# A change to a kernel

A Trainium2 kernel in raw Bass. Each change is traced through the code before it is run; then its result is given, and at the end why.

## The inputs

From the reference program:

~~~python
kernel_name = 'mk_perceiver_d2_seqx_r2_5f44da'
~~~

The reference program's inputs, by name, type and shape:

~~~text
x: float32 [1, 256, 512]
ctx_1024: float32 [1, 25088, 512]
L0_xattn_W: float32 [512, 1024]
L0_xattn_b: float32 [512]
L0_attn_Wqkv: float32 [1536, 512]
L0_attn_bqkv: float32 [1536]
L0_attn_Wo: float32 [512, 512]
L0_attn_bo: float32 [512]
L0_ffn_gate_w: float32 [16, 512]
L0_ffn_gate_bias: float32 [16]
L0_ffn_w1: float32 [16, 384, 512]
L0_ffn_w2: float32 [16, 512, 384]
L0_ffn_w3: float32 [16, 384, 512]
L0_ffn_ws1: float32 [384, 512]
L0_ffn_ws2: float32 [512, 384]
L0_ffn_ws3: float32 [384, 512]
L1_xattn_Wq: float32 [512, 512]
L1_xattn_bq: float32 [512]
L1_xattn_Wk: float32 [512, 512]
L1_xattn_bk: float32 [512]
L1_xattn_Wv: float32 [512, 512]
L1_xattn_bv: float32 [512]
L1_xattn_Wo: float32 [512, 512]
L1_xattn_bo: float32 [512]
L1_attn_w_qkv: float32 [512, 1536]
L1_attn_b_qkv: float32 [1536]
L1_attn_w_o: float32 [512, 512]
L1_attn_b_o: float32 [512]
L1_ffn_gate_w: float32 [512, 8]
L1_ffn_gate_b: float32 [8]
L1_ffn_w1: float32 [8, 512, 2048]
L1_ffn_b1: float32 [8, 2048]
L1_ffn_w2: float32 [8, 2048, 512]
L1_ffn_b2: float32 [8, 512]
L1_ffn_ln_g: float32 [512]
L1_ffn_ln_b: float32 [512]
~~~

## The kernel

This version passes the check below. Parts that the changes do not touch are left out, as marked.

~~~python
from contextlib import ExitStack
import numpy as np
import concourse.bass as bass
from concourse import mybir
P = 128
F32 = mybir.dt.float32
F32R = mybir.dt.float32r
ALU = mybir.AluOpType
ACT = mybir.ActivationFunctionType
AX = mybir.AxisListType
D = 512
NC = 4
NCTX = 25088
GT = 256
NG = NCTX // GT
NT = NCTX // P
NCH = 4 * NT
NST = (NG - 2) // 3
NPAIR = NG // 2
H = 16
SCALE = float(1.0 / np.sqrt(np.float32(32.0)))
NEG = -1.0e30
C_L0Q, C_L0K, C_L1XQ, C_L1XK, C_L1AQ, C_L1AK = 0, 4, 8, 12, 16, 20
R_L0X, R_L0V, R_L0O, R_XV, R_XO, R_AV, R_AO = range(7)
BSLOT = [0, 1, 2, 3, 0, 1, 2]
NPC = 32
LATE_V = {
    763: [(128, 0)], 765: [(128, 1)], 767: [(128, 2)], 769: [(129, 0), (129, 1)], 771: [(129, 2)],
    773: [(130, 0), (130, 1)], 775: [(130, 2)], 777: [(131, 0), (131, 1)], 779: [(131, 2)],
}
TURN_BANK = (4, 5, 0, 1)
TURN_ACT = (0, 1, 9, 11, 13, 15)
MIX = 4
RING = 6
# ... lines 35 to 41 stand in the diff
wkv_hi wv_lo wk_pool sums first_hi early_hi early_lo early_mm early_out p1_mm x_bias mean_rhs mean_mm x_mean
bq_scaled qk_mm qk_out av_mm av_out x_abias sc_mm sc_max sc_exp sc_rcp scaled turn_mm turn_dve turn_act amix_mm amix_out ao_mm x_attn
f0_xs f0_xs_act f0_hi f0_lo f0_plo f0_up f0_silu f0_mul f0_hhi f0_hlo f0_dn f0_acc gate_mm gate_sig gate_comb
ctx_hi ctx_lo kp_mm k_hi k_lo kr_out kr_hi kr_lo q_mm q_out q_split vp_mm v_out s_mm s_max s_exp s_rcp vs mix_mm ot_dve ot_act xo_mm x_xo x_xbias
f1_xs f1_xs_act f1_hi f1_lo f1_plo f1_up f1_gelu f1_hhi f1_hlo f1_dn f1_acc g1_mm g1_sub g1_exp g1_comb g1_turn g1_pt b2_mm b2_out f1_half x_lnb y_out
""".split()
class Tally:
    def __init__(self, sem):
        self.sem, self.n = sem, 0
    def up(self, by=1):
        self.n += by
        return by
class Waits:
    def __init__(self, e, sems):
        self.e, self.sems, self.passed = e, sems, {}
    def wait_ge(self, name, value):
# ... lines 58 to 67 stand in the diff
    return [2 * q + j for q in range(NST) for j in range(2) if (3 * q + 2) // 2 == n]
def v_tile(n):
    return 6 * (n // 4) + n % 4
def v_count(t):
    return 4 * (t // 6) + t % 6 + 1 if t % 6 < 4 else 0
def due_k(k):
    return (k // 8 + 2, (k % 8) // 2) if k % 2 == 0 and k // 8 + 2 < NG else None
def due_v(k):
    if k in LATE_V:
        return LATE_V[k]
    n = (k + 14) // 6
    return [(n, (k + 14) % 6 // 2)] if k % 2 and n < 128 else []
def turned_by(u, n):
    if n in TURN_ACT:
        return "turn_act", len(TURN_ACT) * u + TURN_ACT.index(n) + 1
    return "turn_dve", (16 - len(TURN_ACT)) * u + sum(m not in TURN_ACT for m in range(n + 1))
def lo0(x, m):
    return ("f0_plo", m + 1) if x == 0 and m < 2 else ("f0_lo", 3 * x + m - 1)
def lo1(n, h):
    return ("f1_plo", 2 * h + 2) if n == 0 else ("f1_lo", 4 * (n - 1) + 2 * h + 2)
def build(nc, a):
    ctx = ExitStack()
    with ctx:
        def sb(name, shape, dt=F32, over=None):
            return (over or ctx).enter_context(nc.sbuf_tensor(name, shape, dt))
        X = sb("X", [P, 2, D])
        XT = sb("XT", [P, NC, 256])
        BI = sb("BI", [P, 4, D])
        BC = sb("BC", [P, 24])
        ident = sb("ident", [P, P])
        mask0 = sb("mask0", [P, 384])
        mask1 = sb("mask1", [P, 256])
        lt = sb("lt", [P, 256])
        st = sb("st", [P, 2, 6])
        mv = sb("mv", [P, 2, 2])
        rstd = sb("rstd", [P, 2])
        half = sb("half", [P, 2])
        bq = sb("bq", [P, 2, NC])
        small = sb("small", [P, 1024])
        PB = ctx.enter_context(nc.psum_tensor("PB", [P, 8, 512], F32))
        vscr = nc.dram_tensor("v_scr", (2 * NST, P, D), F32, kind="Internal").ap()
        def bank(b, o=0, n=512):
            return PB[:, b, o:o + n]
        kv_life, ffn_life, life = ExitStack(), ExitStack(), ExitStack()
        WKV = sb("WKV", [P, 4, NC, D], F32R, kv_life)
        RAW = sb("RAW", [P, 3, NC * GT], over=kv_life)
        WF = sb("WF", [P, 2, 3, 1536], over=ffn_life)
        W0 = sb("W0", [P, 4096], over=life)
        AR = sb("AR", [P, 12288], over=life)
        early = ExitStack()
        CS = sb("CS", [P, 4, 2, NC, GT], F32R, early)
        early.close()
        WA = sb("WA", [P, 8192], over=life)
        life.close()
        life = ExitStack()
        WS = sb("WS", [P, 2, 3, 2, 1536], F32R, life)
        XS = sb("XS", [P, 2, NC, 256], F32R, life)
        HS = sb("HS", [P, 2, 3, 2, 256], F32R, life)
        HF = sb("HF", [P, 2, 3, 256], over=life)
        life.close()
        ffn_life.close()
        life = ExitStack()
        CTX = sb("CTX", [P, 3, 2, NC, GT], F32R, life)
        KHL = sb("KHL", [P, 2, 2, NC, GT], F32R, life)
        STK = sb("STK", [P, 2, 4, NC, GT], F32R, life)
        QS = sb("QS", [P, 4, NC, 256], F32R, life)
        V = sb("V", [P, 4, D], over=life)
        KR = sb("KR", [P, 2, GT], over=life)
        VS = sb("VS", [P, RING, P], over=life)
        EE = sb("EE", [P, RING, 4, 256], over=life)
        OT = sb("OT", [P, NC, 256], over=life)
        q_life = ExitStack()
        QHL = sb("QHL", [P, 2, NC, 256], F32R, q_life)
        q_life.close()
        WO = sb("WO", [P, NC, D], over=life)
        life.close()
        kv_life.close()
        life = ExitStack()
        RW = sb("RW", [P, 3, 4096], over=ctx)
        WSA = sb("WSA", [P, 2, 2, 2048], F32R)
        AL = sb("AL", [P, 12288], over=life)
        life.close()
        WSB = sb("WSB", [P, 2, 2, 2048], F32R)
        XS1 = sb("XS1", [P, 2, NC, 256], F32R)
        HS1 = sb("HS1", [P, 4, 2, 256], F32R)
        HF1 = sb("HF1", [P, 4, 256])
        LN = sb("LN", [P, 2, D])
        MS = sb("MS", [P, 1024])
        ACC = sb("ACC", [P, 2, D])
        XNM = sb("XNM", [P, 2, D])
# ... lines 158 to 166 stand in the diff
        SBC = AR[:, 10240:10752].rearrange("p (c i) -> p c i", c=NC)
        class Attention:
            def __init__(self, u, W, A, PT, cq, ck, rv, ro, d_w, mask, blocks, roll):
                NB = len(blocks)
                self.u, self.cq, self.ck, self.rv, self.ro, self.d_w = u, cq, ck, rv, ro, d_w
                self.mask, self.blocks, self.roll, self.NB, self.W = mask, blocks, roll, NB, 128 * NB
                w = self.W
                self.XN = A[:, 9216:10240].rearrange("p (i n) -> p i n", i=2)
                self.QT = A[:, 0:1024].rearrange("p (c i) -> p c i", c=NC)
                self.KT = A[:, 1024:2048].rearrange("p (c i) -> p c i", c=NC)
                self.V = A[:, 2048:3072].rearrange("p (i n) -> p i n", i=2)
                self.SM = A[:, 3072:3072 + 16 * w].rearrange("p (b s w) -> p b s w", b=4, s=4)
                self.PT = [z.rearrange("p (s w) -> p s w", s=4) for z in PT]
                self.ATT = A[:, 11264:12288].rearrange("p (c i) -> p c i", c=NC)
                self.wq = W[:, 0:6144].rearrange("p (c n) -> p c n", c=NC)
                self.wo = W[:, 6144:8192].rearrange("p (c n) -> p c n", c=NC)
                self.rng = {i: [z for z, (q, _) in enumerate(blocks) if q == i] for i in range(2)}
        nm_a = small[:, 0:32].rearrange("p (b s i) -> p b s i", b=4, i=2)
        su_a = small[:, 32:64].rearrange("p (h i) -> p h i", i=2)
        rc_a = small[:, 64:96].rearrange("p (h i) -> p h i", i=2)
        WL = RW[:, 1:3, :].rearrange("p r f -> p (r f)")
        attn = [
            Attention(0, WA, AR, (AR[:, 9216:10752], WA[:, 0:1536]), C_L0Q, C_L0K, R_L0V, R_L0O, "d_wa", mask0,
# ... lines 190 to 196 stand in the diff
        gw0 = small[:, 0:64].rearrange("p (c n) -> p c n", c=NC)
        gb0 = small[:, 64:80]
        comb0 = small[:, 80:112].rearrange("p (i n) -> p i n", i=2)
        sc0 = small[:, 320:352]
        wqx = EE[:, 0:2].rearrange("p b s i -> p (b s i)").rearrange("p (c n) -> p c n", c=NC)
        qf = EE[:, 3].rearrange("p c i -> p (c i)")
        nm, su, rc = (small[:, o:o + 4 * RING].rearrange("p (b s) -> p b s", b=RING) for o in (0, 32, 64))
        KBANK = ((6, 2, 3, 7), (6, 2, 3, 4))
        VBANK = {1: 7}
        def k_done(g, part):
            return (("k_hi", "k_lo")[part], 4 * g + 4) if g < 2 else (("kr_hi", "kr_lo")[part], 4 * (g - 2) + 4)
        WS1 = (WSA, WSB)
        lng, lnb = LN[:, 0], LN[:, 1]
        b2 = MS[0:8, 0:512]
        b1 = MS[:, 512:640]
        gw1 = MS[:, 640:672].rearrange("p (c n) -> p c n", c=NC)
        gbb = MS[:, 672:680]
        pT = MS[0:8, 768:1024].rearrange("p (i n) -> p i n", i=2)
        comb1 = small[:, 80:96].rearrange("p (i n) -> p i n", i=2)
        lg1, rk1, t81 = (small[:, o:o + 16] for o in (112, 128, 144))
        def stack_q(e, s, quarters):
            for q in quarters:
                e.dma_start(
                    QS[32 * q:32 * q + 32, s, :, :].bitcast(F32),
                    QHL[32 * s:32 * s + 32, q // 2, :, :].bitcast(F32)).then_inc(S["d_q"], 16)
        def sync_program(e):
            w = Waits(e, S)
            def load_bias(r):
# ... lines 225 to 238 stand in the diff
            e.dma_start(AR[:, 5120:6144], a["ctx"][5]).then_inc(S["d_second"], 16)
            load_bias(R_XV)
            load_sums(0)
            e.dma_start(AR[:, 3072:4096], a["ctx"][3]).then_inc(S["d_c1"], 16)
# ... lines 243 to 255 stand in the diff
            for r in (R_L0X, R_L0V, R_L0O):
                load_bias(r)
            def load0(x):
                if x >= 2:
                    w.wait_ge(*lo0(x - 2, 1))
                    w.wait_ge(*lo0(x - 2, 2))
                e.dma_start(WF[:, x % 2].rearrange("p m f -> p (m f)"), a["l0f"][x]).then_inc(S[f"d_f{x % 2}"], 16)
            w.wait_ge("early_mm", 2 * LAST_Q)
            e.dma_start(WA[:, 0:6144], a["l0a"][:, 0:6144]).then_inc(S["d_wa"], 16)
            w.wait_ge("d_wa", 16)
            w.wait_ge("wk_pool", NC)
            load0(0)
            for r in KEPT:
                w.wait_ge("early_out", r + 1)
# ... lines 270 to 276 stand in the diff
            load_bias(R_XO)
            w.wait_ge("d_vkept", 16 * len(KEPT))
            load0(1)
            w.wait_ge("x_abias", 2)
            load_bias(R_AO)
            w.wait_ge("av_out", 2)
            load_bias(R_AV)
            w.wait_ge("ln_xn", 6)
            e.dma_start(small[:, 0:80], a["l0g"]).then_inc(S["d_g0"], 16)
            def load_ctx(g):
                if g >= 3:
                    w.wait_ge("ctx_lo", g - 2)
                e.dma_start(RAW[:, g % 3, :], a["ctx"][g]).then_inc(S[f"d_raw{g % 3}"], 16)
            for b in range(6):
                w.wait_ge(f"d_v{b}", 16 * len(range(b, ring_place(2 * NST), 6)))
            for g in range(3):
                load_ctx(g)
            for x in range(2, 17):
                load0(x)
            w.wait_ge("f0_acc", 34)
            e.dma_start(wqx, a["l1x"][:, 0:2048].rearrange("p (c n) -> p c n", c=NC)).then_inc(S["d_wx"], 16)
            def stack_k(g):
                if g >= 2:
                    w.wait_ge("s_mm", 16 * (g - 2) + 16)
                for part in range(2):
                    w.wait_ge(*k_done(g, part))
                    for s in range(4):
                        for q in (part, part + 2):
                            e.dma_start(
                                STK[32 * q:32 * q + 32, g % 2, s, :, :].bitcast(F32),
                                KHL[32 * s:32 * s + 32, g % 2, part, :, :].bitcast(F32)).then_inc(S[f"d_s{g % 2}"], 16)
            def fetch_v(t):
                if t >= 4:
                    w.wait_ge("vs", 4 * (t - 4) + 4)
                r = 2 * (t // 6) + t % 2
                e.dma_start(V[:, t % 4, :], vscr[r]).then_inc(S[f"d_u{t % 2}"], 16)
            load_ctx(3)
            stack_k(0)
            load_ctx(4)
            w.wait_ge("q_split", 1)
            for s in range(3):
                stack_q(e, s, range(4))
            stack_k(1)
            load_ctx(5)
            for k in range(NCH):
                t, c = k // 4, k % 4
                g = t // 2
# ... lines 324 to 352 left out
        def tensor_program(e):
# ... lines 354 to 396 left out
            for n in range(2, NPAIR):
                for r in pair_v(n):
# ... lines 399 to 565 left out
            def project_k(g, ch, kb=4):
                w.wait_ge("ctx_lo", g + 1)
                for z, (wh, xh) in enumerate(PASSES):
                    for c in range(NC):
                        m = e.matmul(bank(kb, 0, GT), WKV[:, wh, c, 128 * ch:128 * ch + 128], CTX[:, g % 3, xh, c, :],
# ... lines 571 to 682 left out
                    w2 = WS1[pc % 2][:, 1, wh, :].rearrange("p (f n) -> p f n", f=4)
                    m = e.matmul(bank(4 + 2 * (x % 2) + i), HS1[:, n % 4, hh, 128 * i:128 * i + 128], w2[:, f, :],
                                 start=(fc == 0 and z == 0), stop=(fc == 15 and z == 2))
                if i:
                    m.then_inc(S["f1_dn"], 1)
                elif n == 127:
                    m.then_inc(S["f1_half"], 1)
            for n in range(128):
                up1(n)
                if n == 1:
                    wait_xt(5)
                    w.wait_ge("d_b1", 16)
                    for i in range(2):
                        for c in range(NC):
                            m = e.matmul(bank(7, 8 * i, 8), XT[:, c, 128 * i:128 * i + 128], gw1[:, c, :],
                                         start=(c == 0), stop=(c == NC - 1))
                    m.then_inc(S["g1_mm"], 1)
                if n >= 2:
                    for i in range(2):
                        down1(n - 2, i)
                if n == 4:
                    w.wait_ge("g1_comb", 1)
                    for i in range(2):
                        m = e.transpose(PB[0:8, 6, 128 * i:128 * i + 128], comb1[:, i, :], ident[:, :])
                    m.then_inc(S["g1_turn"], 1)
                if n == 6:
                    w.wait_ge("g1_pt", 1)
                    w.wait_ge("d_b2", 16)
                    for i in range(2):
                        e.matmul(bank(6 + i), pT[:, i, :], b2, start=True, stop=True).then_inc(S["b2_mm"], 1)
            for i in range(2):
                for n in (126, 127):
                    down1(n, i)
        def scalar_program(e):
            w = Waits(e, S)
            def move_xt(u):
                w.wait_ge("turned", 2 * u + 2)
                e.activation(XT[:, 2:4, :], bank(1).rearrange("p (c i) -> p c i", c=2), ACT.Copy).then_inc(S["xt_act"], 1)
            for c in range(NC):
                w.wait_ge(f"d_wv{c // 2}", 16)
                z = slice(512 * c, 512 * c + 512)
                e.activation(WKV[:, 2, c, :], wraw[:, z], ACT.Copy).then_inc(S["wkv_hi"], 1)
            w.wait_ge("d_first", 16)
            for p, name in enumerate(("first_hi", "early_hi")):
                e.activation(CS[:, 0, 0, 2 * p:2 * p + 2].rearrange("p c j -> p (c j)"),
                             AR[:, 2048 + 512 * p:2560 + 512 * p], ACT.Copy).then_inc(S[name], 1)
            for n in range(2, NPAIR):
# ... lines 730 to 740 stand in the diff
                if n in (12, 15, 18, 21):
                    c = (n - 12) // 3
                    if c == 0:
                        w.wait_ge("d_wk", 16)
# ... lines 745 to 753 stand in the diff
                r = x % 2
                w.wait_ge(f"d_f{r}", 16 * (x // 2 + 1))
                if x >= 2 and m < 2:
                    w.wait_ge("f0_up", 3 * (x - 2) + 3)
                if x >= 2 and m == 2:
                    w.wait_ge("f0_dn", 2 * (x - 2) + 2)
                e.activation(WS[:, r, m, 0, :], WF[:, r, m, :], ACT.Copy).then_inc(S["f0_hi"], 1)
            def attention(A):
                u = A.u
                def project_out(c, qk):
                    w.wait_ge("qk_mm", 8 * u + 2 * c + qk + 1)
                    src = bank(6 + qk, 0, 256)
                    if qk:
                        m = e.activation(A.KT[:, c, :], src, ACT.Identity, bias=BC[:, A.ck + c:A.ck + c + 1])
                    else:
                        m = e.activation(A.QT[:, c, :], src, ACT.Identity, bias=bq[:, u, c:c + 1], scale=SCALE)
                    m.then_inc(S["qk_out"], 1)
                def exps(c):
                    w.wait_ge("sc_max", 3 * (4 * u + c) + 3)
                    for s in range(4):
                        for i in range(2):
                            z0, nz = A.rng[i][0], len(A.rng[i])
                            v = A.SM[:, c, s, 128 * z0:128 * (z0 + nz)]
                            m = e.activation(v, v, ACT.Exp, bias=nm_a[:, c, s, i:i + 1],
                                             accum_out=su_a[:, 4 * c + s, i:i + 1])
                    m.then_inc(S["sc_exp"], 1)
                def turned_out(n):
                    w.wait_ge("turn_mm", 16 * u + n + 1)
                    if n >= 8:
                        w.wait_ge("amix_mm", 4 * u + n // 4 - 1)
                    e.activation(A.PT[n // 4 % 2][:, n % 4, :], bank(TURN_BANK[n % 4], 0, A.W), ACT.Copy).then_inc(S["turn_act"], 1)
                w.wait_ge("d_bc", 16)
                w.wait_ge("bq_scaled", 1)
                for c, qk in ((0, 0), (0, 1), (1, 0)):
                    project_out(c, qk)
                if u == 0:
                    w.wait_ge("mean_mm", 1)
                    split0(0, 0)
                project_out(1, 1)
                project_out(2, 0)
                exps(0)
                project_out(2, 1)
                project_out(3, 0)
                exps(1)
                project_out(3, 1)
                exps(2)
                for n in TURN_ACT[0:2]:
# ... lines 801 to 834 left out
            def k_hi(g, ch, kb=4):
                w.wait_ge("kp_mm", 4 * g + ch + 1)
                e.activation(KHL[:, g % 2, 0, ch, :], bank(kb, 0, GT), ACT.Identity,
# ... lines 838 to 860 left out
            def split1(n, h):
                src = RW[:, n % 3, 2048 * h:2048 * h + 2048]
                w.wait_ge(f"d_p{n % 3}", 16 * (n // 3 + 1))
                if n >= 2:
                    w.wait_ge("f1_dn" if h else "f1_up", 4 * (n - 2) + 4)
                for p in range(2):
                    z = slice(1024 * p, 1024 * p + 1024)
                    e.activation(WS1[n % 2][:, h, 0, z], src[:, z], ACT.Copy).then_inc(S["f1_hi"], 1)
            def gelu(n):
                w.wait_ge("f1_up", n + 1)
                if n >= 4:
                    w.wait_ge("f1_hlo", n - 3)
                e.activation(HF1[:, n % 4, :], bank(n % 4, 0, 256), ACT.Gelu,
                             bias=b1[:, n:n + 1]).then_inc(S["f1_gelu"], 1)
            split1(0, 0)
            split1(0, 1)
            w.wait_ge("turned", 2 * 4 + 2)
            d, s, o = XT[:, 2:4, :], bank(1).rearrange("p (c i) -> p c i", c=2), attn[1].roll
            e.activation(d[:, :, 0:256 - o], s[:, :, o:256], ACT.Copy).then_inc(S["xt_act"], 1)
            e.activation(d[:, :, 256 - o:256], s[:, :, 0:o], ACT.Copy).then_inc(S["xt_act"], 1)
            attention(attn[1])
            take_xt(5, XS1, "f1_xs")
            w.wait_ge("d_b1", 16)
            for n in range(128):
                gelu(n)
                if n == 2:
                    w.wait_ge("g1_sub", 1)
                    e.activation(t81, t81, ACT.Exp).then_inc(S["g1_exp"], 1)
                if n // 4 + 1 < NPC and n % 4 in (1, 2):
                    split1(n // 4 + 1, n % 4 - 1)
        def vector_program(e):
            w = Waits(e, S)
            seq = Tally(S["dve_seq"])
            def moments(src, i):
                e.bn_stats(st[:, i, :], src[:, i, :]).then_inc(seq.sem, seq.up())
                e.wait_ge(seq.sem, seq.n)
                e.bn_aggr(mv[:, i, :], st[:, i, :]).then_inc(seq.sem, seq.up())
                e.wait_ge(seq.sem, seq.n)
                e.tensor_scalar(rstd[:, i:i + 1], mv[:, i, 1:2], 1e-5, None, ALU.add).then_inc(S["ln_var"], 1)
            def normalised(u, i):
                w.wait_ge("ln_rstd", 2 * u + i + 1)
                e.tensor_scalar(xns[u][:, i, :], X[:, i, :], mv[:, i, 0:1], rstd[:, i:i + 1],
                                ALU.subtract, ALU.mult).then_inc(S["ln_xn"], 1)
            def move_xt(u):
                w.wait_ge("turned", 2 * u + 1)
                e.tensor_copy(XT[:, 0:2, :], bank(0).rearrange("p (c i) -> p c i", c=2)).then_inc(S["xt_dve"], 1)
            for c in range(NC):
                z = slice(512 * c, 512 * c + 512)
                w.wait_ge("wkv_hi", c + 1)
                e.tensor_tensor(WKV[:, 3, c, :], wraw[:, z], WKV[:, 2, c, :].bitcast(F32),
                                ALU.subtract).then_inc(S["wv_lo"], 1)
# ... lines 912 to 928 stand in the diff
                    w.wait_ge("d_x", 16)
                    for i in range(2):
                        moments(X, i)
                if n == 6:
                    for i in range(2):
                        normalised(0, i)
                if n == 11:
                    move_xt(0)
            w.wait_ge("sums", NPAIR)
            e.tensor_reduce(csum, sums.rearrange("p (g c) -> p c g", c=NC), axis=AX.X, op=ALU.add).then_inc(seq.sem, seq.up())
            e.wait_ge(seq.sem, seq.n)
            e.tensor_scalar(SBC, csum.unsqueeze(2).to_broadcast([P, NC, P]), 1.0 / NCTX, None,
                            ALU.mult).then_inc(S["mean_rhs"], 1)
            for r in (2 * LAST_Q - 2, 2 * LAST_Q - 1):
                early_out(r)
            w.wait_ge("d_bi0", 16)
            for i in range(2):
                e.tensor_tensor(X[:, i, :], X[:, i, :], BI[:, 0, :], ALU.add).then_inc(S["x_bias"], 1)
            for i in range(2):
                w.wait_ge("p1_mm", i + 1)
                w.wait_ge("x_bias", i + 1)
                e.tensor_tensor(X[:, i, :], X[:, i, :], bank(2 + i), ALU.add).then_inc(seq.sem, seq.up())
            e.wait_ge(seq.sem, seq.n)
            w.wait_ge("mean_mm", 1)
            for i in range(2):
                e.tensor_tensor(X[:, i, :], X[:, i, :], bank(4), ALU.add).then_inc(S["x_mean"], 1)
                w.wait_ge("x_mean", i + 1)
                moments(X, i)
            for i in range(2):
                normalised(1, i)
            early_out(2 * LAST_Q)
            def attention(A):
                u = A.u
                if A.roll:
                    n = 256 - A.roll
                    d, s = XT[:, 0:2, :], bank(0).rearrange("p (c i) -> p c i", c=2)
                    w.wait_ge("turned", 2 * 4 + 1)
                    e.tensor_copy(d[:, :, 0:n], s[:, :, A.roll:256]).then_inc(S["xt_dve"], 1)
                    e.tensor_copy(d[:, :, n:256], s[:, :, 0:A.roll]).then_inc(S["xt_dve"], 1)
                else:
                    move_xt(1)
                    early_out(2 * LAST_Q + 1)
                def values_out(i):
                    w.wait_ge("av_mm", 2 * u + i + 1)
                    e.tensor_tensor(A.V[:, i, :], bank(6 + i), BI[:, BSLOT[A.rv], :], ALU.add).then_inc(S["av_out"], 1)
                def maxima(c):
                    n = 4 * u + c
                    w.wait_ge("sc_mm", n + 1)
                    e.tensor_tensor(A.SM[:, c], PB[:, 0:4, 0:A.W], A.mask[:, 0:A.W].unsqueeze(1).to_broadcast([P, 4, A.W]),
                                    ALU.add).then_inc(S["sc_max"], 1)
                    w.wait_ge("sc_max", 3 * n + 1)
                    for i in range(2):
                        z0, nz = A.rng[i][0], len(A.rng[i])
                        e.tensor_reduce(nm_a[:, c, :, i], A.SM[:, c, :, 128 * z0:128 * (z0 + nz)],
                                        axis=AX.X, op=ALU.max, negate=True).then_inc(S["sc_max"], 1)
                def reciprocals(c):
                    w.wait_ge("sc_exp", 4 * u + c + 1)
                    e.reciprocal(rc_a[:, 4 * c:4 * c + 4], su_a[:, 4 * c:4 * c + 4]).then_inc(S["sc_rcp"], 1)
                def turned_out(n):
                    w.wait_ge("turn_mm", 16 * u + n + 1)
                    if n >= 8:
# ... lines 990 to 995 stand in the diff
                        e.tensor_copy(A.ATT[:, c, 0:A.roll], bank(6 + c % 2, n, A.roll))
                    e.tensor_copy(A.ATT[:, c, A.roll:256], bank(6 + c % 2, 0, n)).then_inc(S["amix_out"], 1)
                w.wait_ge("const", 1)
                w.wait_ge(f"d_bi{BSLOT[A.rv]}", 16 * (u + 1))
                maxima(0)
                maxima(1)
                reciprocals(0)
                maxima(2)
                reciprocals(1)
                w.wait_ge(f"d_bi{BSLOT[A.ro]}", 16 * (u + 1))
                for i in range(2):
                    e.tensor_tensor(X[:, i, :], X[:, i, :], BI[:, BSLOT[A.ro], :], ALU.add).then_inc(S["x_abias"], 1)
                values_out(0)
                maxima(3)
                reciprocals(2)
                values_out(1)
                for n in range(2, 8):
                    turned_out(n)
                reciprocals(3)
                mix_out(0)
                mix_out(1)
                turned_out(8)
                turned_out(10)
                turned_out(12)
                turned_out(14)
                mix_out(2)
                mix_out(3)
                for i in range(2):
                    w.wait_ge("ao_mm", 2 * u + i + 1)
                    e.tensor_tensor(X[:, i, :], X[:, i, :], bank(2 + i), ALU.add).then_inc(S["x_attn"], 1)
                    w.wait_ge("x_attn", 2 * u + i + 1)
                    moments(X, i)
                    normalised(2 + 3 * u, i)
            attention(attn[0])
            def ranks(dst, v, E, n):
                g, t = (small[:, o:o + n * E * E].rearrange("p (g a b) -> p g a b", g=n, a=E) for o in (512, 768))
                vv = v.rearrange("p (g a) -> p g a", g=n)
                o = vv.unsqueeze(2).to_broadcast([P, n, E, E])
                s = vv.unsqueeze(3).to_broadcast([P, n, E, E])
                l = lt[:, :].rearrange("p (a b) -> p a b", a=16)[:, 0:E, 0:E].unsqueeze(1).to_broadcast([P, n, E, E])
                e.wait_ge(seq.sem, seq.n)
                e.tensor_tensor(g, o, s, ALU.is_equal).then_inc(seq.sem, seq.up())
                e.tensor_tensor(t, o, s, ALU.is_gt).then_inc(seq.sem, seq.up())
                e.wait_ge(seq.sem, seq.n - 1)
                e.tensor_tensor(g, g, l, ALU.mult).then_inc(seq.sem, seq.up())
                e.wait_ge(seq.sem, seq.n)
                e.tensor_tensor(g, g, t, ALU.add).then_inc(seq.sem, seq.up())
                e.wait_ge(seq.sem, seq.n)
                e.tensor_reduce(dst.rearrange("p (g a) -> p g a", g=n), g, axis=AX.X, op=ALU.add).then_inc(seq.sem, seq.up())
            def split_xt(u, XS_, name):
                hi, lo = (XS_[:, h].rearrange("p (b c) i -> p b c i", b=2) for h in range(2))
                src = bank(6).rearrange("p (c i) -> p c i", c=2)
                w.wait_ge("turned", 2 * u + 1)
                e.tensor_copy(hi[:, 0], src).then_inc(S[name], 1)
                w.wait_ge(name, 1)
                e.tensor_tensor(lo[:, 0], src, hi[:, 0].bitcast(F32), ALU.subtract).then_inc(S[name], 1)
# ... lines 1052 to 1054 left out
            def split0(x, m):
                r = x % 2
                w.wait_ge("f0_hi", 3 * x + m + 1)
                e.tensor_tensor(WS[:, r, m, 1, :], WF[:, r, m, :], WS[:, r, m, 0, :].bitcast(F32),
# ... lines 1059 to 1161 left out
            def k_lo(g, ch, kb=4):
                w.wait_ge("k_hi", 4 * g + ch + 1)
                e.scalar_tensor_tensor(
                    out=KHL[:, g % 2, 1, ch, :], in0=bank(kb, 0, GT), scalar=BC[:, C_L1XK + ch:C_L1XK + ch + 1],
                    in1=KHL[:, g % 2, 0, ch, :].bitcast(F32), op0=ALU.add, op1=ALU.subtract).then_inc(S["k_lo"], 1)
            def k_raw(g, ch):
# ... lines 1168 to 1171 left out
                e.tensor_scalar(KR[:, n % 2, :], bank(4, 0, GT), BC[:, C_L1XK + ch:C_L1XK + ch + 1], None,
# ... lines 1173 to 1215 left out
            for k in range(NCH):
# ... lines 1217 to 1225 left out
                if k in (8, 9):
                    w.wait_ge("d_bi0", 32)
# ... lines 1228 to 1243 left out
            def split1(n, h):
                src = RW[:, n % 3, 2048 * h:2048 * h + 2048]
                for p in range(2):
                    z = slice(1024 * p, 1024 * p + 1024)
                    w.wait_ge("f1_hi", 4 * n + 2 * h + p + 1)
                    e.tensor_tensor(WS1[n % 2][:, h, 1, z], src[:, z], WS1[n % 2][:, h, 0, z].bitcast(F32),
# ... lines 1250 to 1309 left out
                if n >= 2 and (n - 2) % 16 == 15:
                    for i in range(2):
                        add1((n - 2) // 16, i)
            def y(i):
                w.wait_ge("ln_rstd", 13 + i)
                e.scalar_tensor_tensor(out=ACC[:, i, :], in0=ACC[:, i, :], scalar=mv[:, i, 0:1], in1=lng,
                                       op0=ALU.subtract, op1=ALU.mult).then_inc(seq.sem, seq.up())
                e.wait_ge(seq.sem, seq.n)
                w.wait_ge("x_lnb", i + 1)
                e.scalar_tensor_tensor(out=X[:, i, :], in0=ACC[:, i, :], scalar=rstd[:, i:i + 1], in1=X[:, i, :],
                                       op0=ALU.mult, op1=ALU.add).then_inc(S["y_out"], 1)
            for i in range(2):
                add1(7, i)
                w.wait_ge("f1_acc", 15 + i)
                moments(ACC, i)
            for i in range(2):
                y(i)
        def gpsimd_program(e):
            w = Waits(e, S)
            seq = Tally(S["pool_seq"])
            def chained(m):
                m.then_inc(seq.sem, seq.up())
                e.wait_ge(seq.sem, seq.n)
            chained(e.memset(half[:, :], -0.5))
            chained(e.memset(ident[:, :], 0.0))
            e.affine_select(out=ident[:, :], in_=ident[:, :], compare_op=ALU.not_equal, fill=1.0, base=0,
                            pattern=[[-1, P]], channel_multiplier=1).then_inc(S["ident_set"], 1)
            chained(e.memset(mask0[:, :], 0.0))
            chained(e.affine_select(out=mask0[:, 0:128], in_=mask0[:, 0:128], compare_op=ALU.is_ge, fill=NEG, base=0,
                                    pattern=[[-1, P]], channel_multiplier=1))
            chained(e.affine_select(out=mask0[:, 128:256], in_=mask0[:, 128:256], compare_op=ALU.is_ge, fill=NEG,
                                    base=-1, pattern=[[1, P]], channel_multiplier=-1))
            chained(e.affine_select(out=mask0[:, 256:384], in_=mask0[:, 256:384], compare_op=ALU.is_ge, fill=NEG,
                                    base=0, pattern=[[-1, P]], channel_multiplier=1))
            chained(e.memset(mask1[:, :], 0.0))
            for b in range(2):
                chained(e.memset(mask1[0:64, 128 * b + 64:128 * b + 128], NEG))
                chained(e.memset(mask1[64:128, 128 * b:128 * b + 64], NEG))
            chained(e.memset(lt[:, :], 1.0))
            chained(e.affine_select(out=lt[:, :].rearrange("p (a b) -> p a b", a=16),
                                    in_=lt[:, :].rearrange("p (a b) -> p a b", a=16), compare_op=ALU.is_gt,
                                    fill=0.0, base=0, pattern=[[1, 16], [-1, 16]], channel_multiplier=0))
            e.memset(small[:, 1000:1024], 0.0).then_inc(S["const"], 1)
            def rstd_of(u, i):
                w.wait_ge("ln_var", 2 * u + i + 1)
                e.tensor_tensor(rstd[:, i:i + 1], rstd[:, i:i + 1], half[:, i:i + 1], ALU.pow).then_inc(S["ln_rstd"], 1)
            for n in range(NPAIR):
# ... lines 1357 to 1363 stand in the diff
                if n == 5:
                    for i in range(2):
                        rstd_of(0, i)
                if n in (12, 15, 18, 21):
                    c = (n - 12) // 3
                    z = slice(512 * c, 512 * c + 512)
                    w.wait_ge("wkv_hi", NC + c + 1)
                    e.tensor_tensor(WKV[:, 1, c, :], wraw[:, z], WKV[:, 0, c, :].bitcast(F32),
                                    ALU.subtract).then_inc(S["wk_pool"], 1)
            def attention(A):
                u = A.u
                def scaled(c, h):
                    w.wait_ge("sc_rcp", 4 * u + c + 1)
                    r = rc_a[:, 4 * c + 2 * h:4 * c + 2 * h + 2]
                    for i in range(2):
                        z0, n = A.rng[i][0], 128 * len(A.rng[i])
                        v = A.SM[:, c, 2 * h:2 * h + 2, 128 * z0:128 * z0 + n]
                        m = e.tensor_tensor(v, v, r[:, :, i].unsqueeze(2).to_broadcast([P, 2, n]), ALU.mult)
                    m.then_inc(S["scaled"], 1)
                for c in range(NC):
                    for h in range(2):
                        scaled(c, h)
            w.wait_ge("d_bc", 16)
            e.tensor_scalar(bq[:, 0, :], BC[:, C_L0Q:C_L0Q + NC], SCALE, None, ALU.mult)
            e.tensor_scalar(bq[:, 1, :], BC[:, C_L1AQ:C_L1AQ + NC], SCALE, None, ALU.mult).then_inc(S["bq_scaled"], 1)
            for i in range(2):
                rstd_of(1, i)
            def split0(m):
                w.wait_ge("f0_hi", m + 1)
                e.tensor_tensor(WS[:, 0, m, 1, :], WF[:, 0, m, :], WS[:, 0, m, 0, :].bitcast(F32),
                                ALU.subtract).then_inc(S["f0_plo"], 1)
            split0(0)
            attention(attn[0])
            split0(1)
            for i in range(2):
                rstd_of(2, i)
            for x in range(17):
                for k in range(3):
                    w.wait_ge("f0_hhi", 3 * x + k + 1)
                    e.tensor_tensor(HS[:, x % 2, k, 1, :], HF[:, 1, k, :], HS[:, x % 2, k, 0, :].bitcast(F32),
                                    ALU.subtract).then_inc(S["f0_hlo"], 1)
            for i in range(2):
                rstd_of(3, i)
            def split_lo(g, parts):
                for c in parts:
                    w.wait_ge("ctx_hi", 2 * g + c // 2 + 1)
                    m = e.tensor_tensor(CTX[:, g % 3, 1, c, :], RAW[:, g % 3, GT * c:GT * c + GT],
# ... lines 1411 to 1468 left out
        block = ctx.enter_context(nc.Block())
# ... lines 1470 to 1484 left out
def layout(inp):
# ... lines 1486 to 1494 left out
    ctx = f["ctx_1024"].reshape(NG, GT, NC, P).transpose(0, 3, 2, 1).reshape(NG, P, NC * GT)
# ... lines 1496 to 1508 left out
    return {
        "x": np.ascontiguousarray(f["x"].reshape(2, P, D).transpose(1, 0, 2)),
        "ctx": np.ascontiguousarray(ctx),
# ... lines 1512 to 1538 left out
~~~

## The check

Each version is built for the chip and then run in the instruction-level simulator with its race detector on. The run must end, and the outputs must be finite and agree with the reference within bounds. A version can fail by a data race, a semaphore race, a deadlock, NaN or inf, wrong values, a read of memory that it has not written, or a refusal by the build. The simulator fills memory that was never written with NaN and refuses most reads of bytes that still belong to an earlier tile.

## Change 1, to the kernel above

~~~diff
--- before.py
+++ after.py
@@ -35,7 +35,7 @@
 PASSES = ((0, 0), (0, 1), (1, 0))
 UP_PASSES = ((0, 0), (1, 0), (0, 1))
 SEMAPHORES = """
-d_x d_bc d_wv0 d_wv1 d_wk d_first d_second d_bi0 d_bi1 d_bi2 d_bi3 d_c0 d_c1 d_c2 d_c3 d_v0 d_v1 d_v2 d_v3 d_v4 d_v5 d_vkept
+d_x d_bc d_wv0 d_wv1 d_wk d_first d_second d_bi0 d_bi1 d_bi2 d_bi3 d_c0 d_c1 d_c2 d_c3 d_c4 d_v0 d_v1 d_v2 d_v3 d_v4 d_v5 d_vkept
 d_l0x d_wa d_wao d_f0 d_f1 d_g0 d_raw0 d_raw1 d_raw2 d_wx d_wo d_s0 d_s1 d_q d_u0 d_u1 d_wl
 d_p0 d_p1 d_p2 d_ln d_b2 d_b1 d_out
 dve_seq pool_seq ident_set const ln_var ln_rstd ln_xn turned xt_dve xt_act
@@ -58,10 +58,11 @@
         if self.passed.get(name, 0) < value:
             self.passed[name] = value
             self.e.wait_ge(self.sems[name], value)
-KEPT = range(2 * NST - 15, 2 * NST - 6)
+KEPT = range(0, 12)
+PLACES = 5
 LAST_Q = NST - 1
 def ring_place(r):
-    return r if r < KEPT.start else r - len(KEPT)
+    return r - len(KEPT)
 def cs_place(q):
     return 3 if q == LAST_Q else q % 3
 def pair_v(n):
@@ -158,9 +159,10 @@
         S = {name: ctx.enter_context(nc.semaphore(name)) for name in SEMAPHORES}
         wraw = WF[:, 0].rearrange("p m f -> p (m f)")[:, 0:2048]
         VR = RAW[:, :, :].rearrange("p r f -> p (r f)").rearrange("p (r n) -> p r n", r=6)
-        VKEPT = WF[:, 1].rearrange("p m f -> p (m f)").rearrange("p (r n) -> p r n", r=len(KEPT))
+        VKEPT = [WF[:, 1].rearrange("p m f -> p (m f)")[:, 512 * r:512 * r + 512] for r in range(9)]
+        VKEPT += [AR[:, 10752 + 512 * r:11264 + 512 * r] for r in range(3)]
         def v_place(r):
-            return VKEPT[:, r - KEPT.start] if r in KEPT else VR[:, ring_place(r) % 6]
+            return VKEPT[r] if r in KEPT else VR[:, ring_place(r) % 6]
         sums = small[:, 0:4 * NG]
         csum = small[:, 400:404]
         w0 = W0[:, :].rearrange("p (m c n) -> p m c n", m=2, c=NC)
@@ -190,7 +192,7 @@
                       [(0, 0), (1, 0), (1, 1)], 0),
             Attention(1, WL, AL, (AL[:, 7168:8192], AL[:, 8192:9216]), C_L1AQ, C_L1AK, R_AV, R_AO, "d_wl", mask1, [(0, 0), (1, 1)], 64),
         ]
-        XN0 = AR[:, 9216:10240].rearrange("p (i n) -> p i n", i=2)
+        XN0 = WF[:, 0].rearrange("p m f -> p (m f)")[:, 2048:3072].rearrange("p (i n) -> p i n", i=2)
         XNF = AR[:, 6144:7168].rearrange("p (i n) -> p i n", i=2)
         XNX = EE[:, 2].rearrange("p s i -> p (s i)").rearrange("p (i n) -> p i n", i=2)
         xns = [XN0, attn[0].XN, XNF, XNX, attn[1].XN, XNM]
@@ -225,14 +227,14 @@
                 s = BSLOT[r]
                 e.dma_start(BI[:, s, :], a["brow"][r:r + 1, :].to_broadcast([P, D])).then_inc(S[f"d_bi{s}"], 16)
             def load_sums(n):
-                if n >= 4:
-                    w.wait_ge("sums", n - 3)
+                if n >= PLACES:
+                    w.wait_ge("sums", n - PLACES + 1)
                     for q in range(NST):
-                        if (3 * q + 2) // 2 == n - 4:
+                        if (3 * q + 2) // 2 == n - PLACES:
                             w.wait_ge("early_lo", q + 1)
-                e.dma_start(
-                    AR[:, 2048 * (n % 4):2048 * (n % 4) + 2048].rearrange("p (g f) -> p g f", g=2),
-                    a["ctx"][2 * n:2 * n + 2].rearrange("g p f -> p g f")).then_inc(S[f"d_c{n % 4}"], 16)
+                o = 2048 * (n % PLACES)
+                e.dma_start(AR[:, o:o + 2048].rearrange("p (g f) -> p g f", g=2),
+                            a["ctx"][2 * n:2 * n + 2].rearrange("g p f -> p g f")).then_inc(S[f"d_c{n % PLACES}"], 16)
             e.dma_start(wraw[:, 0:1024], a["wkv"][:, 2048:3072]).then_inc(S["d_wv0"], 16)
             e.dma_start(wraw[:, 1024:2048], a["wkv"][:, 3072:4096]).then_inc(S["d_wv1"], 16)
             e.dma_start(AR[:, 2048:3072], a["ctx"][2]).then_inc(S["d_first"], 16)
@@ -243,13 +245,14 @@
             e.dma_start(AR[:, 4096:5120], a["ctx"][4]).then_inc(S["d_c2"], 16)
             load_sums(4)
             load_sums(3)
+            load_sums(3)
             e.dma_start(X[:, :, :], a["x"]).then_inc(S["d_x"], 16)
             e.dma_start(BC[:, :], a["bcol"]).then_inc(S["d_bc"], 16)
             for n in range(NPAIR):
                 if n == NPAIR - 8:
                     e.dma_start(W0[:, :], a["l0x"]).then_inc(S["d_l0x"], 16)
-                if 0 < n < NPAIR - 4:
-                    load_sums(n + 4)
+                if n + PLACES < NPAIR:
+                    load_sums(n + PLACES)
                 if n == 6:
                     w.wait_ge("wv_lo", NC)
                     e.dma_start(wraw, a["wkv"][:, 0:2048]).then_inc(S["d_wk"], 16)
@@ -270,7 +273,7 @@
                 e.dma_start(vscr[r], v_place(r)).then_inc(S["d_vkept"], 16)
             w.wait_ge("early_mm", 2 * NST)
             e.dma_start(WA[:, 6144:8192], a["l0a"][:, 6144:8192]).then_inc(S["d_wao"], 16)
-            for r in range(KEPT.stop, 2 * NST):
+            for r in range(2 * NST - 6, 2 * NST):
                 w.wait_ge("early_out", r + 1)
                 e.dma_start(vscr[r], v_place(r)).then_inc(S[f"d_v{ring_place(r) % 6}"], 16)
             w.wait_ge("x_bias", 2)
@@ -730,11 +733,11 @@
                 for r in pair_v(n)[0:2:2]:
                     q = r // 2
                     g = 3 * q + 2
-                    src = AR[:, 2048 * (n % 4) + 1024 * (g % 2):][:, 0:1024]
+                    src = AR[:, 2048 * (n % PLACES) + 1024 * (g % 2):][:, 0:1024]
                     if q == 1:
                         w.wait_ge("d_second", 16)
                     else:
-                        w.wait_ge(f"d_c{n % 4}", 16 * (n // 4 + 1))
+                        w.wait_ge(f"d_c{n % PLACES}", 16 * (n // PLACES + 1))
                     if 3 <= q < LAST_Q:
                         w.wait_ge("early_mm", 2 * (q - 3) + 2)
                     e.activation(CS[:, cs_place(q), 0].rearrange("p c j -> p (c j)"), src, ACT.Copy).then_inc(S["early_hi"], 1)
@@ -745,9 +748,9 @@
                     z = slice(512 * c, 512 * c + 512)
                     e.activation(WKV[:, 0, c, :], wraw[:, z], ACT.Copy).then_inc(S["wkv_hi"], 1)
                 for r in pair_v(n - 5):
-                    if r < KEPT.start:
+                    if KEPT.stop <= r < 2 * NST - 6:
                         w.wait_ge("early_out", r + 1)
-                        e.dma_start(vscr[r], v_place(r)).then_inc(S[f"d_v{r % 6}"], 16)
+                        e.dma_start(vscr[r], v_place(r)).then_inc(S[f"d_v{ring_place(r) % 6}"], 16)
                 if n == 11:
                     move_xt(0)
             def split0(x, m):
@@ -912,17 +915,17 @@
             def early_out(r):
                 w.wait_ge("early_mm", r + 1)
                 w.wait_ge("d_bi3", 16)
-                if r not in KEPT and r >= 6:
+                if r not in KEPT and ring_place(r) >= 6:
                     w.wait_ge(f"d_v{ring_place(r) % 6}", 16 * (ring_place(r) // 6))
                 e.tensor_tensor(v_place(r), bank(5 + r % 3), BI[:, BSLOT[R_XV], :], ALU.add).then_inc(S["early_out"], 1)
             for n in range(NPAIR):
-                w.wait_ge(f"d_c{n % 4}", 16 * (n // 4 + 1))
+                w.wait_ge(f"d_c{n % PLACES}", 16 * (n // PLACES + 1))
                 if n in (1, 2):
                     w.wait_ge(("d_first", "d_second")[n - 1], 16)
                 e.tensor_reduce(
-                    sums[:, 8 * n:8 * n + 8], AR[:, 2048 * (n % 4):2048 * (n % 4) + 2048].rearrange("p (g f) -> p g f", f=GT),
+                    sums[:, 8 * n:8 * n + 8], AR[:, 2048 * (n % PLACES):2048 * (n % PLACES) + 2048].rearrange("p (g f) -> p g f", f=GT),
                     axis=AX.X, op=ALU.add).then_inc(S["sums"], 1)
-                for r in pair_v(n - 1):
+                for r in range(2) if n == 0 else pair_v(n - 1) if n != 2 else ():
                     if r // 2 < LAST_Q - 1:
                         early_out(r)
                 if n == 4:
@@ -990,6 +993,8 @@
                         w.wait_ge("amix_mm", 4 * u + n // 4 - 1)
                     e.tensor_copy(A.PT[n // 4 % 2][:, n % 4, :], bank(TURN_BANK[n % 4], 0, A.W)).then_inc(S["turn_dve"], 1)
                 def mix_out(c):
+                    if u == 0:
+                        w.wait_ge("d_vkept", 16 * len(KEPT))
                     w.wait_ge("amix_mm", 4 * u + c + 1)
                     n = 256 - A.roll
                     if A.roll:
@@ -1357,7 +1362,7 @@
                 for r in pair_v(n)[0:2:2]:
                     q = r // 2
                     g = 3 * q + 2
-                    src = AR[:, 2048 * (n % 4) + 1024 * (g % 2):][:, 0:1024]
+                    src = AR[:, 2048 * (n % PLACES) + 1024 * (g % 2):][:, 0:1024]
                     d = [CS[:, cs_place(q), h].rearrange("p c j -> p (c j)") for h in range(2)]
                     w.wait_ge("early_hi", q + 1)
                     e.tensor_tensor(d[1], src, d[0].bitcast(F32), ALU.subtract).then_inc(S["early_lo"], 1)
~~~

### Trace

1. The diff in order.
- SEMAPHORES gains `d_c4`.
- `KEPT` becomes 0..11, `PLACES = 5`, and `ring_place(r)` becomes r − 12.
- `VKEPT` becomes nine rows in WF[:,1] plus three in AR 10752:12288.
- `XN0` moves from AR 9216 to WF[:,0] columns 2048:3072.
- `load_sums` uses five places of 2048 columns and `d_c{n % 5}`.
- A second `load_sums(3)` follows the first in the sync prologue, and the loop now issues `load_sums(n + PLACES)` while n + 5 < 49.
- The last V stores run over 58..63.
- Scalar, vector and Pool use n % 5 places. The scalar V stores cover 12..57.
- Vector `early_out` uses the new ring, and rows 0, 1 move to n = 0.
- `mix_out` for u = 0 waits for `d_vkept` at 192.

2. Constants: NG = 98, NPAIR = 49, NST = 32, 2·NST = 64. Places 0..4 cover AR 0:10240. SBC is 10240:10752 and the three kept rows are 10752:12288, so AR is exactly filled. WF[:,1] holds 4608 columns = 9 × 512, and XN0 ends at 3072 of 4608, past `wraw` (0:2048). No two of these overlap while the sums are loaded.

3. Ring of V rows: r = 12..63 gives places 0..51. `early_out(18)` has place 6 and waits `d_v0` ≥ 16, raised by the store of r = 12. `early_out(58)` has place 46 and waits `d_v4` ≥ 16·7; places 4, 10, ..., 40 are seven stores, the last being r = 52 from scalar. Scalar's loop reaches pair_v(43), which is q = 28, r = 56, 57, so all rows through 57 are stored there. The final waits `range(b, ring_place(64), 6)` cover 52 places. The ring counts agree.

4. Kept rows against attention: could `ATT` (AR 11264:12288) overwrite kept rows before their stores end? ATT is written in `mix_out`, which for u = 0 first waits `d_vkept` ≥ 16·12 = 192, twelve stores. Sync issues those after `early_out` ≥ r + 1. PT ends at AR 10752. `load0(1)` also waits for `d_vkept` before overwriting WF[:,1]. This closes.

5. XN0 against `load0(0)`: that load writes all of WF[:,0]. Sync first waits `early_mm` ≥ 62, `d_wa` and `wk_pool` ≥ 4. XN0 is written at vector n = 6, and its readers are the turns for `move_xt(0)` at n = 11. Vector passes that wait before the late `early_out` calls, whose release of PSUM banks feeds later early matmuls; the tensor lines are left out. The scalar `move_xt(0)` also stands at n = 11, before `wkv_hi` reaches 8 at n = 21, and `wk_pool` = 4 needs that. The turns therefore precede the load.

6. Moving `early_out(0)`, `early_out(1)` to n = 0: can vector block in a cycle? They wait `early_mm` ≥ 1, 2 and `d_bi3`. Row 0 needs `first_hi`, `early_hi` (scalar, on `d_first`) and Pool's `early_lo`, plus `wv_lo`, which vector signals before the loop. None of the printed producers waits on `sums`. Sync issues `load_bias(R_XV)` before the loads. For n = 1, pair_v(0) is empty; n = 2 skips pair_v(1); n = 3 takes rows 2, 3. Each row is handled once. The tensor lines for q = 0 are left out, but no cycle shows in print.

7. `load_sums` at first trips: place 0 raises `d_c0` by 16; ctx[3] and ctx[4] raise `d_c1`, `d_c2`; `load_sums(4)` writes AR 8192:10240 under `d_c4` with no wait, since 4 < PLACES, and it is the first writer of that place. Loop n = 0 issues load 5 after `sums` ≥ 1. Load 6 waits `sums` ≥ 2 and `early_lo` ≥ 1 for q = 0. Pairs 0..48 are each issued at least once, the last being n = 43 for pair 48.

8. The doubled line: is `load_sums(3)` harmless when issued twice? For n = 3 the test `n >= PLACES` is false, so neither call waits. Both write AR[:, 6144:8192], from ctx[6:8], and both add 16 to `d_c3`. The two starts stand next to each other on the sync queue. The Trainium skill's DMA page says descriptors of one queue start in order but that a later one finishing does not show an earlier one has finished writing; the ordering is the completion semaphore. No wait on `d_c3` stands between them. Two writes to 2048 columns on all 128 partitions are thus unordered. The values are equal, but a race detector concerns itself with the accesses.

9. Readers: vector at n = 3 waits `d_c3` ≥ 16·(3//5 + 1) = 16 and reads AR 6144:8192. Sixteen can come from a mixture of both DMAs' engine increments, and the second DMA may still be writing during the reduce. That is a further data race and an ambiguous wait.

10. Middle trip: at n = 8 vector waits `d_c3` ≥ 32, which the duplicate already satisfies before load 8 has landed. `load_sums(8)` waits `sums` ≥ 4, then writes the same place while the reduce for n = 8 may read it. Every later use of place 3 is one load behind. At n = 48 the wait is 16·10 = 160, while loads 3, 3, 8, ..., 48 total 176. The scalar reads of place 3 have the same shift, as with q = 5 (g = 17, n = 8).

11. Ranking: the ring, kept rows and XN0 moves close. The duplicated load gives two unordered writes at the start of the run, on every schedule, before any wait on `d_c3` is passed. The ambiguous `d_c3` wait (a semaphore race) and the stale sums (wrong values) come after it. The forecast is a data race on AR 6144:8192, with the semaphore race the nearest alternative.

Verdict before the run: it fails with a data race (chance of passing: 3 in 100).

### Result

The version failed with a data race.

~~~text
RaceCondition: Single-core race (core 0)
WRITE(AR) without proper synchronization with prior op WRITE(AR) that updates d_c3 to 16, but this WRITE only waited on d_c3 >= 0. Both are SDMA packets (numbered per (queue, engine) ring, over the whole run, in the order their producers registered them): prior is packets on HWDGE queue of SP (qSPDynamicHW) engines 0,1,2,3,4,5,6,7,8,9,10,11,12,13,14,15 (#9 on engine 0); current is packets on HWDGE queue of SP (qSPDynamicHW) engines 0,1,2,3,4,5,6,7,8,9,10,11,12,13,14,15 (#10 on engine 0): same ring (engine 0), but no packet from #9 up to (not including) #10 carries DMB or WB, and a bit on the l [cut]
Prior Instruction I-61 :  SP DMACopy out=[dt.float32@AR_set+6144:[[12288, 128], [1024, 2], [1, 1024]]] in=[dt.float32@in_ctx_set+786432:[[1024, 128], [131072, 2], [1, 1024]]] queue=qSPDynamicHW mode=Copy oob_is_err=True cce_op=AluOpType.bypass single_packet=False ant_dge_precooked=True  update:S[d_c3]+=16
Current Instruction I-62 :  SP DMACopy out=[dt.float32@AR_set+6144:[[12288, 128], [1024, 2], [1, 1024]]] in=[dt.float32@in_ctx_set+786432:[[1024, 128], [131072, 2], [1, 1024]]] queue=qSPDynamicHW mode=Copy oob_is_err=True cce_op=AluOpType.bypass single_packet=False ant_dge_precooked=True  update:S[d_c3]+=16
~~~

## Trying a fix

Step 8 found this fault. Prior I-61 and current I-62 are the doubled `load_sums(3)`, both writing AR 6144:8192 under `d_c3`; the "only waited on d_c3 >= 0" is I-62's missing wait. One call supplies pair 3 and restores the counts of steps 9 and 10.

~~~diff
--- before.py
+++ after.py
@@ -246,5 +246,4 @@
             load_sums(4)
             load_sums(3)
-            load_sums(3)
             e.dma_start(X[:, :, :], a["x"]).then_inc(S["d_x"], 16)
             e.dma_start(BC[:, :], a["bcol"]).then_inc(S["d_bc"], 16)
~~~

One load now fills place 3 first, and the loads of pairs 3, 8, ..., 48 raise `d_c3` to 160, which equals the last wait of 16·10. No wait, place or space total is added. What could remain is a second fault that this early stop hid, in the moved `XN0`, the kept rows or the left-out tensor lines; the printed waits order the first two, so a pass is likely. Chance of passing: 92 in 100.

The patched version passed the check.

The run confirms that removing the second `load_sums(3)` closes the fault and that no second fault was hidden behind it in the simulator; the patched version was not run on a chip. The patch cures the fault and adds no order. It gives up no part of the change: five places, twelve kept rows and the moved `XN0` all stay. No other printed call loads a pair into its place a second time.

## Why change 1 failed

The deciding rule is on the DMA page of the Trainium skill: of two DMAs on one ring a later write is not ordered after an earlier write, and sharing the queue is not a substitute for a wait on the completion semaphore. Before the change `load_sums(3)` was called once, so place 3 had a single first writer and needed no wait below the threshold, which was then `if n >= 4`.

The two writes carry equal bytes, so their order alone would leave the same data on a chip. The surplus count could harm it, as step 10 shows at n = 8: the reduce may read place 3 before load 8 has landed. This follows from the code and was not run.

The trace in hindsight. The forecast of a data race was right, and step 8 decided it. Step 5, and the try after it for `XN0`, leaned on left-out tensor lines for the turns; step 5 leaned on them for the bank release too, and step 6 did so for the matmuls of q = 0. Step 10's total recounts: place 3 serves 3, 8, ..., 48, ten loads, plus one copy, 11 · 16 = 176 against a last wait of 160. The shifted waits of steps 9 and 10 are absent from the patched version, since only the surplus call caused them. Its pass also supports, for the simulator, what steps 3 to 6 held of the V ring, the kept rows, `XN0` and the earlier `early_out`.

To carry over. When a change rearranges prefetch calls around a ring of places, list each place's issued loads and compare 16 times their count with the waits; a repeated call below the wait threshold gives both two unordered writes and a semaphore one load ahead.
